# A change to a kernel

A Trainium2 kernel in Tile for eight cores. Each change is traced through the code before it is run; then its result is given, and at the end why.

## The inputs

From the reference program:

~~~python
kernel_name = 'mk_macaron_d1_jaxref_r8_2eb955'
~~~

The reference program's inputs, by name, type and shape, before any split over the cores:

~~~text
L0_attn_x: bfloat16 [4, 1024, 128]
L0_attn_Wq_down: bfloat16 [128, 1024]
L0_attn_Wk_down: bfloat16 [128, 1024]
L0_attn_Wv_down: bfloat16 [128, 1024]
L0_attn_Wq_up_c: bfloat16 [64, 4]
L0_attn_Wq_up_e: bfloat16 [64, 4]
L0_attn_Wk_up_c: bfloat16 [64, 4]
L0_attn_Wk_up_e: bfloat16 [64, 4]
L0_attn_Wv_up: bfloat16 [64, 8]
L0_attn_Wc: bfloat16 [128, 128]
L0_ffn_gate_w: bfloat16 [8, 128]
L0_ffn_gate_b: bfloat16 [8]
L0_ffn_expert_w: bfloat16 [8, 128, 128]
L0_ffn_expert_b: bfloat16 [8, 128]
~~~

## The kernel

This version passes the check below.

~~~python
import numpy as np
import ml_dtypes
import concourse.bass as bass
from concourse import mybir
F32 = mybir.dt.float32
BF = mybir.dt.bfloat16
I32 = mybir.dt.int32
HF = mybir.dt.float16
ACT = mybir.ActivationFunctionType
ALU = mybir.AluOpType
ENG = mybir.EngineType
AX = mybir.AxisListType
GROUPS = [list(range(8))]
EXP_SHIFT = -30.0
L_MIN, L_MAX = 1e-30, 1e30
SCALE = float(1.0 / np.sqrt(8.0))
def input_shard_spec():
    eight = ("core_a", "core_b", "hbm")
    return {
        "L0_attn_x": (("core_a", "core_b"), None, None),
        "L0_attn_Wq_down": (None, eight),
        "L0_attn_Wk_down": (None, eight),
        "L0_attn_Wv_down": (None, eight),
    }
def _consts():
    p = np.arange(128)
    ident = np.eye(128)
    tri = (p[None, :] >= p[:, None]).astype(np.float64)
    fold = (p[:, None] % 16 == np.arange(16)[None, :]).astype(np.float64)
    hm = ((p[:, None] % 32) // 8 == np.arange(4)[None, :]).astype(np.float64)
    emask = np.tile(p[:, None] // 16 == np.arange(8)[None, :], (1, 8)).astype(np.float64)
    return np.concatenate([ident, tri, fold, hm, emask], 1).astype(ml_dtypes.bfloat16)
def _tables():
    inv = 1.0 / 10000.0 ** (np.arange(0, 4, 2, dtype=np.float32) / 4)
    rows = np.arange(128)
    out = np.zeros((2, 128, 1026), np.float32)
    for half in range(2):
        pos = np.concatenate([np.arange(128) + 128 * t for t in (half, 3 - half, 4 + half, 7 - half)])
        ang = pos[None, :].astype(np.float32) * inv[rows % 2][:, None]
        cs = np.stack([np.cos(ang).reshape(128, 4, 128), np.sin(ang).reshape(128, 4, 128)], 2)
        cs[rows % 8 >= 4, :, 0] = 1.0
        cs[rows % 8 >= 4, :, 1] = 0.0
        out[half, :, 0:1024] = cs.reshape(128, 1024)
        out[half, :, 1024] = float(half == 1)
        out[half, :, 1025] = float(half == 0)
    return out.astype(np.float16)
def kernel(tc, ins, outs):
    nc = tc.nc
    out = outs[0]
    x_in = ins["L0_attn_x"]
    mm = nc.tensor.matmul
    dve, act, pool = nc.vector, nc.scalar, nc.gpsimd
    cst_d = nc.inline_tensor(_consts())
    tab_d = nc.inline_tensor(_tables())
    with (
        tc.sbuf_pool(name="sb", bufs=1) as sb,
        tc.sbuf_pool(name="pp", bufs=8) as pp,
        tc.psum_pool(name="ps", bufs=2) as ps,
        tc.manual_schedule(engines={ENG.PE, ENG.DVE, ENG.Activation}),
    ):
        xall = sb.tile([128, 8, 128], BF, name="xall")
        xv = x_in[0].rearrange("(t p) d -> p t d", p=128)
        cst = sb.tile([128, cst_d.shape[1]], BF, name="cst")
        tab = sb.tile([128, 1026], HF, name="tab")
        gw = sb.tile([8, 128], BF, name="gw")
        gb = sb.tile([128, 8], BF, name="gb")
        we = sb.tile([128, 8, 128], BF, name="we")
        bias = sb.tile([128, 8], BF, name="bias")
        wd = sb.tile([128, 3, 128], BF, name="wd")
        up = sb.tile([64, 2, 2, 8], BF, name="up")
        upv = sb.tile([64, 8], BF, name="upv")
        wc = sb.tile([128, 128], BF, name="wc")
        pool.memset(gb[:], 0.0)
        pool.memset(up[:], 0.0)
        warm = sb.tile([128, 512], BF, name="warm")
        dve.memset(warm[:], 0.0)
        for g in range(4):
            q = (nc.sync, nc.scalar)[g % 2]
            q.dma_start(out=xall[:, 2 * g : 2 * g + 2, :], in_=xv[:, 2 * g : 2 * g + 2, :])
        act.preload_act_table_set("natural_log_exp_and_others")
        pid = nc.partition_id(engines=[ENG.SP, ENG.DVE])
        half = pid % 2
        peer = pid // 2 * 2 + (1 - half)
        own_tiles = (half, 3 - half, 4 + half, 7 - half)
        nc.sync.dma_start(out=cst[:], in_=cst_d[:])
        nc.sync.dma_start(out=gw[:], in_=ins["L0_ffn_gate_w"][:])
        nc.sync.dma_start(out=gb[0:1, :], in_=ins["L0_ffn_gate_b"][None, :])
        nc.scalar.dma_start(out=we[:], in_=ins["L0_ffn_expert_w"].rearrange("e (j i) d -> (e j) i d", i=8))
        nc.scalar.dma_start(out=bias[:], in_=ins["L0_ffn_expert_b"].rearrange("e (j i) -> (e j) i", i=8))
        for i, w in enumerate(("L0_attn_Wk_down", "L0_attn_Wq_down", "L0_attn_Wv_down")):
            nc.sync.dma_start(out=wd[:, i, :], in_=ins[w][:])
        for a, w in enumerate(("k", "q")):
            for b, e in enumerate(("e", "c")):
                pool.dma_start(out=up[:, a, 0, 4 * b : 4 * b + 4], in_=ins[f"L0_attn_W{w}_up_{e}"][:])
        pool.dma_start(out=upv[:], in_=ins["L0_attn_Wv_up"][:])
        nc.sync.dma_start(out=tab[:], in_=tab_d[bass.ds(half, 1)].rearrange("o p f -> (o p) f"))
        nc.sync.dma_start(out=wc[:], in_=ins["L0_attn_Wc"][:])
        xp = sb.tile([128, 2, 256], BF, name="xp")
        xr = x_in[0].rearrange("(t m r) d -> t m (r d)", m=64, r=2)
        for s in range(4):
            nc.sync.dma_start(
                out=xp[64 * (s % 2) : 64 * (s % 2) + 64, s // 2, :],
                in_=xr[bass.ds(own_tiles[s], 1)].rearrange("o m f -> (o m) f"),
            )
        ident = cst[:, 0:128]
        tri = cst[:, 128:256]
        fold = cst[:, 256:272]
        hm = cst[:, 272:276]
        emask = cst[:, 276:340].rearrange("p (r e) -> p r e", e=8)
        onesb = sb.tile([128, 128], BF, name="onesb")
        pool.memset(onesb[:], 1.0)
        identh = sb.tile([128, 128], HF, name="identh")
        v = sb.tile([128, 4, 16, 9], BF, name="v")
        pool.memset(v[:], 1.0)
        for a in range(2):
            rot = up[:, a, 1, 0:4].rearrange("p (i t) -> p i t", t=2)
            se = up[:, a, 0, 0:4].rearrange("p (i t) -> p i t", t=2)
            pool.tensor_scalar(rot[:, :, 0], se[:, :, 1], -1.0, None, ALU.mult)
            pool.tensor_copy(rot[:, :, 1], se[:, :, 0])
        hmask = sb.tile([128, 4, 128], HF, name="hmask")
        pool.tensor_copy(hmask[:], hm[:, :, None].to_broadcast([128, 4, 128]))
        def bn(src, mv, t, name):
            st = sb.tile([128, 6], F32, name=f"{name}st{t}")
            dve.bn_stats(st[:], src)
            dve.bn_aggr(mv[:, t, :], st[:])
        def ln_rstd(mv, rs, a, b):
            act.activation(rs[:, a:b], mv[:, a:b, 1], ACT.Ln, bias=1e-5)
            act.activation(rs[:, a:b], rs[:, a:b], ACT.Exp, scale=-0.5)
        def ln_apply(src, mv, rs, t, xn):
            dve.tensor_scalar(xn, src, mv[:, t, 0:1], rs[:, t : t + 1], ALU.subtract, ALU.mult)
        def gate_logits(gp, xnT):
            mm(gp, onesb[:], gb[:], start=True, stop=False, skip_group_check=True)
            mm(gp, xnT, gwT[:], start=False, stop=True, skip_group_check=True)
        def send_counts(cnt, name):
            call = sb.tile([128, 8, cnt.shape[-1]], F32, name=name + "call")
            with tc.collective(replica_groups=GROUPS, shared_outs=[call[:]], sems=1) as cc:
                inc = cc.remote_dma_broadcast_einops(call[:], cnt, remote_sem=cc.sems[0], repeat="R p f -> S p R f")
                cc.wait_inc(cc.sems[0], inc, acquire=[call[:]])
            return call
        def fold_counts(call, name):
            junk = sb.tile([128, 8, 8], F32, name=name + "junk")
            tot = sb.tile([128, 1], F32, name=name + "tot")
            dve.scalar_tensor_tensor(
                junk[:], call[:, :, 0:8], 0.5 / 8192.0, emask, ALU.mult, ALU.mult, accum_out=tot[:]
            )
            cf = sb.tile([128, 16], BF, name=name + "cf")
            dve.tensor_scalar(cf[:], fold, tot[:], None, ALU.mult)
            return cf
        wps = ps.tile([128, 512], F32, tag="s", name="wps")
        for _ in range(11):
            mm(wps[:], warm[:, 0:128], warm[:], start=True, stop=True)
        xs = sb.tile([128, 4, 128], BF, name="xs")
        mv1 = sb.tile([128, 4, 2], F32, name="mv1")
        rs1 = sb.tile([128, 4], F32, name="rs1")
        xn1 = sb.tile([128, 4, 128], HF, name="xn1")
        xnT1 = sb.tile([128, 512], HF, name="xnT1")
        gwT = sb.tile([128, 8], HF, name="gwT")
        weT = sb.tile([128, 8, 128], BF, name="weT")
        st1 = [sb.tile([128, 6], F32, name=f"l1st{s}") for s in range(4)]
        def own_x(s):
            return xall[:, bass.ds(own_tiles[s], 1), :].rearrange("p o d -> p (o d)")
        for p in range(2):
            for s in (2 * p, 2 * p + 1):
                dve.bn_stats(st1[s][:], own_x(s))
            for s in (2 * p, 2 * p + 1):
                dve.bn_aggr(mv1[:, s, :], st1[s][:])
            ln_rstd(mv1, rs1, 2 * p, 2 * p + 2)
            if p == 0:
                act.copy(identh[:], ident)
        tg = ps.tile([128, 8], BF, tag="sc", name="tg")
        nc.tensor.transpose(tg[:], gw[:], ident[0:8, 0:8])
        tq1 = [ps.tile([128, 2, 128], HF, tag=f"y{h}", bufs=1, name=f"tq1{h}") for h in range(2)]
        for s in range(4):
            ln_apply(own_x(s), mv1, rs1, s, xn1[:, s, :])
        tw = [ps.tile([128, 4, 128], BF, tag="s", name="tw") for _ in range(2)]
        for g in range(2):
            for s in (2 * g, 2 * g + 1):
                nc.tensor.transpose(tq1[g][:, s % 2, :], xn1[:, s, :], identh[:])
            for i in range(4):
                nc.tensor.transpose(tw[g][:, i, :], we[:, 4 * g + i, :], ident)
            act.copy(weT[:, 4 * g : 4 * g + 4, :], tw[g][:])
        dve.tensor_copy(gwT[:], tg[:])
        for g in range(2):
            dve.tensor_copy(xnT1[:, 256 * g : 256 * g + 256], tq1[g][:].rearrange("p t d -> p (t d)"))
        for s in range(4):
            dve.tensor_copy(xs[:, s, :], own_x(s))
        gp1 = ps.tile([128, 4, 8], F32, tag="y0", bufs=1, name="gp1")
        for s in range(4):
            gate_logits(gp1[:, s, :], xnT1[:, 128 * s : 128 * s + 128])
        mx1 = sb.tile([128, 4, 8], F32, name="mx1")
        for s in range(4):
            dve.max(mx1[:, s, :], gp1[:, s, :])
        oh1 = sb.tile([128, 4, 8], BF, name="oh1")
        dve.tensor_tensor(oh1[:], gp1[:], mx1[:, :, 1:2].to_broadcast([128, 4, 8]), ALU.is_ge)
        cp1 = ps.tile([128, 8], F32, tag="sc", name="cp1")
        cnt1 = sb.tile([128, 8], F32, name="cnt1")
        R1 = sb.tile([128, 8, 512], BF, name="R1")
        ztag = [{"tag": "s"}, {"tag": "s"}, {"tag": "y1", "bufs": 1}, {"tag": "y0", "bufs": 1}]
        zps = [None] * 8
        def z_mm(i):
            zps[i] = ps.tile([128, 512], F32, name=f"zp{i}", **ztag[i % 4])
            mm(zps[i][:], weT[:, i, :], xnT1[:], start=True, stop=True)
        def z_relu(i, eng):
            z = zps[i][:]
            if eng is act:
                act.activation(R1[:, i, :], z, ACT.Relu, bias=bias[:, i : i + 1])
            else:
                dve.tensor_scalar(R1[:, i, :], z, bias[:, i : i + 1], 0.0, ALU.add, ALU.max)
        wdT = sb.tile([64, 3, 2, 128], BF, name="wdT")
        twd = ps.tile([64, 3, 2, 128], BF, tag="sc", name="twd")
        pe_ = ps.tile([128, 80], F32, tag="sc", name="pe_")
        weff1 = sb.tile([128, 80], HF, name="weff1")
        weff = sb.tile([128, 8, 80], HF, name="weff")
        z_mm(0)
        z_mm(1)
        z_mm(2)
        for s in range(4):
            mm(cp1[:], onesb[:], oh1[:, s, :], start=s == 0, stop=s == 3)
        dve.tensor_copy(cnt1[:], cp1[:])
        call1 = send_counts(cnt1[:], "c1")
        for i in range(3):
            for h in range(2):
                nc.tensor.transpose(twd[:, i, h, :], wd[:, i, 64 * h : 64 * h + 64], ident)
        z_relu(0, act)
        dve.tensor_copy(wdT[:], twd[:])
        z_mm(3)
        z_relu(1, dve)
        z_relu(2, act)
        for a in range(2):
            o = pe_[:, 32 * a : 32 * a + 32].rearrange("p (t h c) -> p h t c", t=2, h=2)
            for h in range(2):
                mm(o[:, h], wdT[:, a, h, :], up[:, a], start=True, stop=True, skip_group_check=True)
        for h in range(2):
            mm(pe_[:, 64 + 8 * h : 72 + 8 * h], wdT[:, 2, h, :], upv[:], start=True, stop=True, skip_group_check=True)
        dve.tensor_copy(weff1[:], pe_[:])
        with tc.collective(replica_groups=GROUPS, shared_outs=[weff[:]], sems=1) as cc:
            inc = cc.remote_dma_broadcast_einops(weff[:], weff1[:], remote_sem=cc.sems[0], repeat="R p f -> S p R f")
            cc.wait_inc(cc.sems[0], inc, acquire=[weff[:]])
        z_mm(4)
        z_mm(5)
        z_relu(3, act)
        z_mm(6)
        z_relu(4, dve)
        z_relu(5, act)
        z_mm(7)
        z_relu(6, dve)
        z_relu(7, act)
        cf1 = fold_counts(call1, "c1")
        x1 = sb.tile([128, 4, 128], F32, name="x1")
        mv2 = sb.tile([128, 4, 2], F32, name="mv2")
        rs2 = sb.tile([128, 4], F32, name="rs2")
        xn2 = sb.tile([128, 4, 128], HF, name="xn2")
        xnT2 = sb.tile([128, 4, 128], HF, name="xnT2")
        kq = sb.tile([128, 2, 4, 128], HF, name="kq")
        qm = [sb.tile([128, 4, 128], HF, name=f"qm{s}") for s in range(4)]
        cs = tab[:, 0:1024].rearrange("p (s a t) -> p s a t", s=4, a=2)
        wkq = sb.tile([128, 4, 8, 16], HF, name="wkq")
        def mask_queries(dst, src):
            dve.tensor_tensor(dst[:], src[:, None, :].to_broadcast([128, 4, 128]), hmask[:], ALU.mult)
        f1 = [None] * 3
        def combine1(s):
            i = min(s, 2)
            if f1[i] is None:
                kw = {"tag": f"y{i}", "bufs": 1} if i < 2 else {"tag": "s"}
                f1[i] = ps.tile([128, 1 + i // 2, 128], F32, name=f"f1{i}", **kw)
            o = f1[i][:, s - i, :].rearrange("p (j i) -> p i j", i=8)
            for i in range(8):
                mm(o[:, i, :], R1[:, i, 128 * s : 128 * s + 128], cf1[:], start=True, stop=True, skip_group_check=True)
        def add_x1(i):
            n = 1 + i // 2
            dve.tensor_tensor(x1[:, i : i + n, :], xs[:, i : i + n, :], f1[i][:], ALU.add)
        st2 = [sb.tile([128, 6], F32, name=f"l2st{s}") for s in range(4)]
        def bn2a(s):
            dve.bn_stats(st2[s][:], x1[:, s, :])
        def bn2b(s):
            dve.bn_aggr(mv2[:, s, :], st2[s][:])
        def prep(s):
            ln_apply(x1[:, s, :], mv2, rs2, s, xn2[:, s, :])
            yield
            tq = ps.tile([128, 128], HF, tag="sc", name="tq2")
            nc.tensor.transpose(tq[:], xn2[:, s, :], identh[:])
            (act.copy if s < 2 else dve.tensor_copy)(xnT2[:, s, :], tq[:])
            yield
            pj = ps.tile([128, 4, 128], F32, tag="sc", name="pj")
            for g in range(4):
                w = wkq[:, g].rearrange("p r c -> p (r c)")
                mm(pj[:, g, :], w, xnT2[:, s, :], start=True, stop=True, skip_group_check=True)
            vp = ps.tile([128, 128], F32, tag="sc", name="vp")
            mm(vp[:], xnT2[:, s, :], weff[:, :, 64:80], start=True, stop=True)
            vdst, vsrc = v[:, s, :, 0:8], vp[:].rearrange("p (h c) -> p h c", c=8)
            if s < 2:
                act.copy(vdst, vsrc)
            yield
            t4 = sb.tile([128, 2, 2, 128], HF, name=f"t4{s}")
            dve.tensor_tensor(
                t4[:],
                pj[:].rearrange("p (a b) t -> p a b t", a=2),
                cs[:, s, None, :, :].to_broadcast([128, 2, 2, 128]),
                ALU.mult,
            )
            yield
            dve.tensor_tensor(kq[:, :, s, :], t4[:, :, 0, :], t4[:, :, 1, :], ALU.add)
            if s >= 2:
                dve.tensor_copy(vdst, vsrc)
            yield
            mask_queries(qm[s], kq[:, 1, s, :])
            yield
        Y = [None, None]
        def kt(i):
            return kq[:, 0, i, :]
        def kpt(i):
            return kp[i // 2][:, 128 * (i % 2) : 128 * (i % 2) + 128]
        def scores(un):
            q, k, vv, s, diag, both, u = un
            sp = ps.tile([128, 8, 128], F32, tag="s", name="sp")
            for w in range(2):
                g = 2 * u + w
                r = slice(32 * g, 32 * g + 32)
                kw = {"tile_position": (96, 0)} if g == 3 else {}
                o = sp[:, 4 * w : 4 * w + 4, :]
                mm(o, k()[r], q[r], start=True, stop=True, **kw)
            return sp
        def expo(un, sp):
            P = pp.tile([128, 8, 128], BF, name="P")
            act.activation(P[:], sp[:], ACT.Exp, bias=EXP_SHIFT, scale=SCALE)
            return P
        def causal(un, P):
            if un[4]:
                dve.tensor_tensor(P[:], P[:], tri[:, None, :].to_broadcast([128, 8, 128]), ALU.mult)
        def values(un, P):
            q, k, vv, s, diag, both, u = un
            yb, si = s // 2, s % 2
            start = Y[yb] is None
            if start:
                Y[yb] = ps.tile([128, 2, 16, 9], F32, tag=f"y{yb}", bufs=1, name=f"Y{yb}")
            for j in range(8):
                h = 8 * u + j
                o = Y[yb][:, :, h, :] if both else Y[yb][:, si, h, :]
                mm(o, P[:, j, :], vv(h), start=start and j == 0, stop=False, skip_group_check=True)
        x2 = [sb.tile([128, 2, 128], F32, name=f"x2{g}") for g in range(2)]
        mv3 = sb.tile([128, 4, 2], F32, name="mv3")
        rs3 = sb.tile([128, 4], F32, name="rs3")
        yT = [sb.tile([128, 256], BF, name=f"yT{g}") for g in range(2)]
        ys = sb.tile([128, 4, 16, 9], F32, name="ys")
        cl = sb.tile([128, 4, 16], F32, name="cl")
        okc = sb.tile([128, 1], F32, name="okc")
        R2 = sb.tile([128, 8, 512], BF, name="R2")
        xnT3 = sb.tile([128, 512], HF, name="xnT3")
        cnt2 = [sb.tile([128, 9], F32, name=f"cnt2{s}") for s in range(4)]
        f2 = [None, None]
        def residual(g):
            kw = {"tag": "y0", "bufs": 1} if g == 0 else {"tag": "sc"}
            f2[g] = ps.tile([128, 2, 128], F32, name=f"f2{g}", **kw)
            for r in range(2):
                mm(
                    f2[g][:, r, :],
                    yT[g][:, r::2],
                    wc[:],
                    start=r == 0,
                    stop=False,
                    skip_group_check=True,
                )
            for r in range(2):
                combine_rows(g, r, R1, cf1)
        def combine_rows(g, r, R, cf):
            o = f2[g][:, r, :].rearrange("p (j i) -> p i j", i=8)
            for i in range(8):
                mm(
                    o[:, i, :],
                    R[:, i, 256 * g + r : 256 * g + 256 : 2],
                    cf[:],
                    start=False,
                    stop=R is R2,
                    skip_group_check=True,
                )
        def tail(s):
            g, si = s // 2, s % 2
            last = s == 3
            rec = sb.tile([128, 16], F32, name=f"rec{s}")
            yn = sb.tile([128, 16, 8], BF, name=f"yn{s}")
            y = ys[:, s]
            if last:
                y = Y[g][:, si]
            else:
                dve.tensor_copy(y, Y[g][:, si])
            dve.reciprocal(rec[:], y[:, :, 8])
            dve.tensor_tensor(yn[:], y[:, :, 0:8], rec[:, :, None].to_broadcast([128, 16, 8]), ALU.mult)
            if last:
                dve.tensor_copy(ys[:, s, :, 8], y[:, :, 8])
            yield
            ty = ps.tile([128, 128], BF, tag="sc", name="ty")
            nc.tensor.transpose(ty[:], yn[:].rearrange("p h c -> p (h c)"), ident)
            yTs = yT[g][:, 128 * si : 128 * si + 128]
            dve.tensor_copy(yTs, ty[:])
            yield
            ap = ps.tile([128, 128], F32, tag="sc", name="ap")
            mm(ap[:], yTs, wc[:], start=True, stop=True)
            dve.tensor_tensor(x2[g][:, si, :], x1[:, s, :], ap[:], ALU.add)
            bn(x2[g][:, si, :], mv3, s, "l3")
            yield
            if not last:
                yield
                yield
            ln_rstd(mv3, rs3, s, s + 1)
            oh = sb.tile([128, 9], BF, name=f"oh3{s}")
            if last:
                l = ys[:, :, :, 8]
                dve.tensor_scalar(cl[:], l, L_MIN, L_MAX, ALU.max, ALU.min)
                dve.scalar_tensor_tensor(cl[:], cl[:], 1.0, l, ALU.mult, ALU.is_equal, accum_out=okc[:])
            xn = sb.tile([128, 128], HF, name=f"xn3{s}")
            ln_apply(x2[g][:, si, :], mv3, rs3, s, xn[:])
            if last:
                dve.tensor_copy(oh[:, 8:9], okc[:])
            else:
                pool.memset(oh[:, 8:9], 0.0)
            yield
            tq = ps.tile([128, 128], HF, tag="sc", name="tq3")
            nc.tensor.transpose(tq[:], xn[:], identh[:])
            xnT = xnT3[:, 128 * s : 128 * s + 128]
            dve.tensor_copy(xnT, tq[:])
            yield
            gp = ps.tile([128, 8], F32, tag="sc", name="gp3")
            gate_logits(gp[:], xnT)
            mx = sb.tile([128, 8], F32, name=f"mx3{s}")
            dve.max(mx[:], gp[:])
            dve.tensor_scalar(oh[:, 0:8], gp[:], mx[:, 1:2], None, ALU.is_ge)
            yield
            cp = ps.tile([128, 9], F32, tag="sc", name="cp3")
            mm(cp[:], onesb[:], oh[:], start=True, stop=True)
            if s == 0:
                dve.tensor_copy(cnt2[0][:], cp[:])
            else:
                dve.tensor_tensor(cnt2[s][:], cnt2[s - 1][:], cp[:], ALU.add)
            yield
        def experts(i, n, s, m, tag, relu):
            kw = {"tag": "y0", "bufs": 1} if tag == "y0" else {"tag": tag}
            z = ps.tile([128, n, 128 * m], F32, name="ze", **kw)
            t = slice(128 * s, 128 * (s + m))
            for k in range(n):
                mm(z[:, k, :], weT[:, i + k, :], xnT3[:, t], start=True, stop=True, skip_group_check=True)
            for k in range(n):
                b = bias[:, i + k : i + k + 1]
                if relu is act:
                    act.activation(R2[:, i + k, t], z[:, k, :], ACT.Relu, bias=b)
                else:
                    dve.tensor_scalar(R2[:, i + k, t], z[:, k, :], b, 0.0, ALU.add, ALU.max)
        kvx = {}
        units = []
        def add(q, k, vv, s, diag=False, both=False):
            for u in range(2):
                units.append((q, k, vv, s, diag, both, u))
        def own(s, k):
            add(qm[s], lambda: kt(k), lambda h: v[:, k, h], s, diag=k == s)
        def other(s, k):
            add(qm[s], lambda: kpt(k), lambda h: vpr[k // 2][:, k % 2, h], s)
        def cross(i):
            add(qx[i], lambda: kx[i], lambda h: vx[i][:, h], 2 * i, both=True)
        qx = [sb.tile([128, 4, 128], HF, name=f"qx{i}") for i in range(2)]
        kx = [sb.tile([128, 128], HF, name=f"kx{i}") for i in range(2)]
        vx = [sb.tile([128, 16, 2, 9], BF, name=f"vx{i}") for i in range(2)]
        kp = [sb.tile([128, 256], HF, name=f"kp{i}") for i in range(2)]
        vpr = [sb.tile([128, 2, 16, 9], BF, name=f"vpr{i}") for i in range(2)]
        allk = [sb.tile([128, 8, 256], HF, name=f"allk{i}") for i in range(2)]
        allv = [sb.tile([128, 8, 288], BF, name=f"allv{i}") for i in range(2)]
        selB = tab[:, 1024:1025]
        selA = tab[:, 1025:1026]
        for s, k in ((0, 0), (1, 0), (1, 1), (2, 0), (2, 1), (2, 2)):
            own(s, k)
        cross(0)
        other(1, 0)
        other(2, 0)
        other(2, 1)
        cross(1)
        for k in range(4):
            own(3, k)
        for k in range(3):
            other(3, k)
        def exchange_kv(i):
            with tc.collective(replica_groups=GROUPS, shared_outs=[allk[i][:], allv[i][:]], sems=1) as cc:
                i1 = cc.remote_dma_broadcast_einops(
                    allk[i][:],
                    kq[:, 0, 2 * i : 2 * i + 2, :].rearrange("p s t -> p (s t)"),
                    remote_sem=cc.sems[0],
                    repeat="R p f -> S p R f",
                )
                i2 = cc.remote_dma_broadcast_einops(
                    allv[i][:],
                    v[:, 2 * i : 2 * i + 2].rearrange("p t h c -> p (t h c)"),
                    remote_sem=cc.sems[0],
                    repeat="R p f -> S p R f",
                )
                cc.wait_inc(cc.sems[0], i1 + i2, acquire=[allk[i][:], allv[i][:]])
        def cross_q(i):
            qs = sb.tile([128, 128], HF, name=f"qs{i}")
            dve.tensor_scalar(qs[:], kq[:, 1, 2 * i + 1, :], selA, None, ALU.mult)
            dve.scalar_tensor_tensor(qs[:], kq[:, 1, 2 * i, :], selB, qs[:], ALU.mult, ALU.add)
            mask_queries(qx[i], qs[:])
        def peer_kv(i):
            dve.tensor_copy(kp[i][:], allk[i][:, bass.ds(peer, 1), :].rearrange("p o f -> p (o f)"))
            dve.tensor_copy(
                vpr[i][:].rearrange("p t h c -> p (t h c)"),
                allv[i][:, bass.ds(peer, 1), :].rearrange("p o f -> p (o f)"),
            )
            dve.tensor_scalar(kx[i][:], kp[i][:, 128:256], selA, None, ALU.mult)
            dve.scalar_tensor_tensor(kx[i][:], kp[i][:, 0:128], selB, kx[i][:], ALU.mult, ALU.add)
            dve.tensor_scalar(vx[i][:, :, 0, :], vpr[i][:, 0], selB, None, ALU.mult)
            dve.tensor_scalar(vx[i][:, :, 1, :], vpr[i][:, 1], selA, None, ALU.mult)
        gens = [prep(s) for s in range(4)]
        def go(g, n=1):
            for _ in range(n):
                next(gens[g])
        for s in range(4):
            combine1(s)
        add_x1(0)
        bn2a(0)
        bn2b(0)
        ln_rstd(mv2, rs2, 0, 1)
        add_x1(1)
        bn2a(1)
        go(0)
        bn2b(1)
        ln_rstd(mv2, rs2, 1, 2)
        go(0)
        dve.tensor_copy(wkq[:], weff[:, :, 0:64].rearrange("p r (g x) -> p g r x", g=4))
        add_x1(2)
        go(0)
        go(1)
        bn2a(2)
        go(1)
        go(0)
        bn2a(3)
        go(1)
        go(0)
        bn2b(2)
        bn2b(3)
        go(0)
        ln_rstd(mv2, rs2, 2, 4)
        LAG = 3
        n = len(units)
        sps, Ps = {}, {}
        tails = []
        side = {
            0: [lambda: exchange_kv(0), lambda: go(2)],
            1: [lambda: go(2, 3), lambda: go(3)],
            2: [lambda: go(3)],
            3: [lambda: go(3, 3)],
            4: [lambda: exchange_kv(1)],
            7: [lambda: cross_q(0)],
            8: [lambda: cross_q(1)],
            9: [lambda: peer_kv(0)],
            17: [lambda: peer_kv(1)],
            35: [lambda: residual(0)],
        }
        ends = {13: (0,), 15: (1,), 21: (2,)}
        for u in range(2):
            sps[u] = scores(units[u])
        go(1)
        go(2)
        go(1, 2)
        go(2)
        go(3)
        for u in range(n):
            Ps[u] = expo(units[u], sps.pop(u))
            if u + 2 < n:
                sps[u + 2] = scores(units[u + 2])
            if u - LAG >= 0:
                values(units[u - LAG], Ps.pop(u - LAG))
            for f in side.get(u, ()):
                f()
            if u >= 2:
                causal(units[u - 2], Ps[u - 2])
            for t in list(tails):
                if next(t, "end") == "end":
                    tails.remove(t)
            if u - LAG in ends:
                tails += [tail(s) for s in ends[u - LAG]]
        for u in range(n - 2, n):
            causal(units[u], Ps[u])
        for u in range(n - LAG, n):
            values(units[u], Ps.pop(u))
        for t in tails:
            for _ in t:
                pass
        def last_tail():
            t3 = tail(3)
            for i in range(7):
                next(t3)
                for k in ((0, 1), (), (2,), (3, 4), (5,), (6, 7), ())[i]:
                    experts(k, 1, 0, 3, "s", act)
                if i == 2:
                    residual(1)
            call2 = send_counts(cnt2[3][:], "c2")
            experts(0, 4, 3, 1, "s", act)
            experts(4, 4, 3, 1, "s", dve)
            return fold_counts(call2, "c2"), call2
        def finish(cf2):
            fin = sb.tile([128, 2, 2, 128], BF, name="fin")
            every = [sb.tile([128, 8, 256], BF, name=f"every{g}") for g in range(2)]
            for g in range(2):
                for r in range(2):
                    combine_rows(g, r, R2, cf2)
                dve.tensor_tensor(
                    fin[:, g].rearrange("p r d -> p (r d)"),
                    f2[g][:].rearrange("p r d -> p (r d)"),
                    xp[:, g, :],
                    ALU.add,
                )
            with tc.collective(replica_groups=GROUPS, shared_outs=[every[0][:], every[1][:]], sems=2) as cc:
                for g in range(2):
                    inc = cc.remote_dma_broadcast_einops(
                        every[g][:],
                        fin[:, g].rearrange("p r d -> p (r d)"),
                        remote_sem=cc.sems[g],
                        repeat="R p f -> S p R f",
                    )
                for g in range(2):
                    cc.wait_inc(cc.sems[g], inc, acquire=[every[g][:]])
            ov = out.rearrange("b (t m r) d -> t m b (r d)", m=64, r=2)
            queues = (nc.sync, nc.scalar, nc.gpsimd, nc.sync)
            for g in range(2):
                ev = every[g][:].rearrange("p (b a) f -> a p b f", a=2)
                for a in range(2):
                    for si in range(2):
                        tile_i = (a, 3 - a, 4 + a, 7 - a)[2 * g + si]
                        queues[2 * a + si].dma_start(out=ov[tile_i], in_=ev[a, 64 * si : 64 * si + 64])
        cf2, call2 = last_tail()
        okn = sb.tile([1, 1], F32, name="okn")
        bad = sb.tile([1, 1], I32, name="bad")
        finish(cf2)
        dve.tensor_reduce(okn[:], call2[0:1, :, 8], AX.X, ALU.add)
        dve.tensor_scalar(bad[:], okn[:], 65535.5, None, ALU.is_lt)
        flag = nc.values_load(bad[0:1, 0:1], min_val=0, max_val=1)
        def row(g):
            return slice(32 * g, 32 * g + 32), ({"tile_position": (96, 0)} if g == 3 else {})
        with tc.If(flag > 0):
            negtri = sb.tile([128, 128], BF, name="negtri")
            dve.tensor_scalar(negtri[:], tri, 1.0, 1e30, ALU.subtract, ALU.mult)
            identf = sb.tile([128, 128], F32, name="identf")
            dve.tensor_copy(identf[:], ident)
            onesf = sb.tile([16, 128], F32, name="onesf")
            dve.memset(onesf[:], 1.0)
            ms = sb.tile([128, 6, 16], F32, name="ms")
            dve.memset(ms[:], -1e30)
            for q, k, vv, s, diag, both, u in units:
                sp = ps.tile([128, 8, 128], F32, tag="s", name="sq")
                for w in range(2):
                    r, kw = row(2 * u + w)
                    for j in range(4):
                        o = sp[:, 4 * w + j, :]
                        if diag:
                            mm(o, negtri[:], ident, start=True, stop=False, skip_group_check=True)
                        mm(o, q[r, j, :], k()[r], start=not diag, stop=True, skip_group_check=True, **kw)
                red = pp.tile([128, 8], F32, name="red")
                dve.tensor_reduce(red[:], sp[:], AX.X, ALU.max)
                mrow = ms[:, 4 + s // 2 if both else s, 8 * u : 8 * u + 8]
                dve.tensor_tensor(mrow, mrow, red[:], ALU.max)
            for i in range(2):
                cr = ms[:, 4 + i, :]
                t_ = pp.tile([128, 16], F32, name="mt")
                nb = pp.tile([128, 1], F32, name="nb")
                for sel, s in ((selB, 2 * i), (selA, 2 * i + 1)):
                    dve.tensor_scalar(nb[:], sel, 1.0, 1e30, ALU.subtract, ALU.mult)
                    dve.tensor_scalar(t_[:], cr, sel, None, ALU.mult)
                    dve.tensor_scalar(t_[:], t_[:], nb[:], None, ALU.add)
                    dve.tensor_tensor(ms[:, s, :], ms[:, s, :], t_[:], ALU.max)
                dve.tensor_scalar(cr, ms[:, 2 * i + 1, :], selA, None, ALU.mult)
                dve.scalar_tensor_tensor(cr, ms[:, 2 * i, :], selB, cr, ALU.mult, ALU.add)
            neg = sb.tile([16, 6, 16, 128], F32, name="neg")
            for i in range(6):
                mt = ps.tile([16, 128], F32, tag="sc", name="mtp")
                nc.tensor.transpose(mt[:], ms[:, i, :], identf[:])
                dve.scalar_tensor_tensor(
                    neg[:, i],
                    mt[:, None, :].to_broadcast([16, 16, 128]),
                    -1.0,
                    identf[0:16, 0:16, None].to_broadcast([16, 16, 128]),
                    ALU.mult,
                    ALU.mult,
                )
            Y[0] = Y[1] = None
            for un in units:
                q, k, vv, s, diag, both, u = un
                sp = ps.tile([128, 8, 128], F32, tag="s", name="sp")
                for w in range(2):
                    r, kw = row(2 * u + w)
                    o = sp[:, 4 * w : 4 * w + 4, :]
                    h = 8 * u + 4 * w
                    nm = neg[:, 4 + s // 2 if both else s, h : h + 4, :]
                    mm(o, onesf[:], nm, start=True, stop=False, skip_group_check=True)
                    if diag:
                        for j in range(4):
                            mm(o[:, j, :], ident, negtri[:], start=False, stop=False, skip_group_check=True)
                    mm(o, k()[r], q[r], start=False, stop=True, skip_group_check=True, **kw)
                P = pp.tile([128, 8, 128], BF, name="P")
                act.activation(P[:], sp[:], ACT.Exp, scale=SCALE)
                values(un, P)
            for s in range(3):
                for _ in tail(s):
                    pass
            residual(0)
            cf2, call2 = last_tail()
            finish(cf2)
~~~

## The check

Each version is built for the chip and then run in the instruction-level simulator with its race detector on. The run must end, and the outputs must be finite and agree with the reference within bounds. A version can fail by a data race, a semaphore race, a deadlock, NaN or inf, wrong values, a read of memory that it has not written, or a refusal by the build. The simulator fills memory that was never written with NaN and refuses most reads of bytes that still belong to an earlier tile. Tile gives a tile its slot at its first write; tiles of one tag take their slots in the order in which the code first writes them, while other ready work may be reordered; a deadlock over slots is found when the kernel is built.

## Change 1, to the kernel above

~~~diff
--- before.py
+++ after.py
@@ -11,7 +11,7 @@
 ENG = mybir.EngineType
 AX = mybir.AxisListType
 GROUPS = [list(range(8))]
-EXP_SHIFT = -30.0
+EXP_SHIFT = -66.0
 L_MIN, L_MAX = 1e-30, 1e30
 SCALE = float(1.0 / np.sqrt(8.0))
 def input_shard_spec():
~~~

### Trace

1. The diff has one hunk, and it alters one number: `EXP_SHIFT = -30.0` becomes `-66.0`. The constant is read in `expo`, as the bias of `act.activation(P[:], sp[:], ACT.Exp, bias=EXP_SHIFT, scale=SCALE)`. No tile, tag, bank, semaphore, shape or index changes. Affected by value only: P, Y, `ys`, `rec`, `cl`, `okc`, column 8 of `cnt2`, `bad`, `flag`.

2. Is the operand legal? The bias is still a float immediate to an ACTIVATE, in the position where -30.0 stood, with PSUM input and a bf16 SBUF output. The Trainium skill gives the computation as func(scale*in + bias) in fp32. `bias=1e-5` in `ln_rstd` is another arbitrary immediate. No new AP appears, so the build meets nothing different.

3. Does P still fit bf16? For a score z = SCALE*s, P = exp(z - 66). At z = 0 this is about 2.2e-29; at z = 5, 3.2e-27; at z = -5, 1.5e-31. The smallest normal bf16 is about 1.2e-38, so P stays normal down to z of about -21. bf16 has the exponent range of fp32, so relative precision is unchanged. An fp16 tile would have underflowed here, but `P = pp.tile([128, 8, 128], BF, name="P")` is bf16.

4. Does the shift cancel? `values` multiplies P by `vv(h)`, whose ninth column is 1 from `pool.memset(v[:], 1.0)`, into fp32 PSUM. Column 8 is l, the sum of P. In `tail`, `rec` = 1/l and `yn` = y[0:8]*rec. With one key at z = 0: l = 2.2e-29, rec = 4.5e28, y about 2e-29, product about 1. rec is finite in fp32 and `yn` is bf16 at ordinary size. Cross units use the same shift, and `vx` scales the ones column by selB or selA, so they add into the same l consistently. The shift cancels across own, other and cross units.

5. Is fp32 rounding of the argument harmful? At magnitude 66 the spacing is 2^-17, about 7.6e-6, which is a relative error of that order in P, far below bf16's 2^-9. The table error is relative as well.

6. Does the guard fire? `cl` clamps l to [1e-30, 1e30] and counts equality. For a row with one key, l < 1e-30 needs z < 66.0 - 69.08 reversed in sign, that is z < about -3.08. Rows with many keys sum n terms: 512 keys near z = 0 give 1.1e-26, well inside. Only early rows are exposed, row 0 in 16 heads of each batch first. The range of the weights is not printed, so whether any such z is below -3.08 cannot be settled. Both branches need tracing.

7. Guard clear: per partition `okc` = 4*16 = 64, exact in bf16. `cp3` over 128 partitions adds 8192, and eight cores make 65536. `tensor_scalar(bad[:], okn[:], 65535.5, None, ALU.is_lt)` gives 0 and the If is skipped. The outputs from the first `finish` stand, with step 4's values.

8. Guard fired: one miss gives 65535, below 65535.5, so flag = 1. Do cores diverge at the collectives inside the If? `okn` sums `call2[0:1, :, 8]`, which holds every core's count, so all cores take the same branch. The fallback does not use EXP_SHIFT: `act.activation(P[:], sp[:], ACT.Exp, scale=SCALE)` runs on scores minus the row maximum.

9. Fallback values: `negtri` is 0 or -1e30. In the max pass `mm(o, negtri[:], ident, ...)` transposes the mask to [query, key]; in the second pass `ident, negtri` leaves [key, query]. `neg` is -m on a diagonal, which `onesf` sums to -m per query. Cross rows take the selected tile's maximum through selA and selB. l is then at least about 1, `tail` normalises it, and `finish` rewrites the output. This is right arithmetic.

10. Could the first pass give NaN before the fallback? That needs l = 0 or a reciprocal overflow, at z below about -22 for the only key of a row. The normalised inputs and 1/sqrt(8) scale make that remote unless the weights are large; the printed lines do not show them.

11. Overflow: z would have to exceed 135 for l above 1e30, further off than before.

12. Ordering and counts of instructions, waits and collectives are identical in the main path, so no new race or slot cycle arises there. Whether the If body runs is the only change in flow.

13. The riskiest point is a single-key row falling below L_MIN. If it does not, step 4's `yn` closes it; if it does, the max-subtracted pass closes it. The remaining risk is a fallback run under the race detector or scores far below zero. The forecast is a pass.

Verdict before the run: it passes the check (chance of passing: 83 in 100).

### Result

The version failed with a data race.

~~~text
concourse.bass_interp.WorkerRaceCondition: Worker process crashed during simulation: 1 (exit code 1), 2 (exit code 1), 3 (exit code 1), 4 (exit code 1), 5 (exit code 1), 6 (exit code 1), 7 (exit code 1), 8 (exit code 1)
Worker 1 raised bass_rust.PsumBankConflict: PSUM bank conflict (core 0): PE WRITE(sp_1817) and the earlier PE WRITE(sp_1817) both use PSUM bank 1, partitions 0-31, and nothing orders them: the earlier instruction is PE instruction #1882 and engine PE is only synchronized with PE instructions through #1868. PSUM collision: two Tensor Engine matmuls from different row tiles (stationary operands at SBUF partitions 0 and 32, tiling mode 32x128) write the same PSUM bank quadrant (partitions 0-127 and 0-127) without ordering. The PE array runs different row tiles of one tiling mode concurrently; on  [cut]
Prior Instruction I-1824 :  PE Matmult out=[dt.float32@sp_1817_set+512:[[1024, 128], [1, 512]]] in=[dt.float32@neg_1798_set+512:[[12288, 16], [1, 512]], dt.float32@onesf_1274_set:[[128, 16], [1, 128]]] start_tensor_calc=True stop_tensor_calc=False tile_size=(32, 128) tile_position=(0, 0)  layer=timed_kernel
Current Instruction I-1829 :  PE Matmult out=[dt.float32@sp_1817_set+512:[[1024, 128], [1, 512]]] in=[dt.float16@qm0_317_set+16384:[[512, 32], [1, 512]], dt.float16@kq_316_set+32768:[[1024, 32], [1, 128]]] start_tensor_calc=False stop_tensor_calc=True tile_size=(32, 128) tile_position=(32, 0) ldweights=False  update:S[PE_88]+=12 layer=timed_kernel
Prior Instruction Traceback:
File "kernel.py", line 689, in kernel
mm(o, onesf[:], nm, start=True, stop=False, skip_group_check=True)
~~~

## Trying a fix

The message names two writes of bank 1 of `sp_1817`: the earlier, I-1824, is `mm(o, onesf[:], nm, ...)`, whose 16-partition operands put it on row tile 0 in mode 32x128; the current one, I-1829, is the key product of `qm0` and `kq` from partition 32, row tile 32, same mode. The text is cut after "on". `EXP_SHIFT = -66.0` sets it off: some row sum fell below `L_MIN`, so `flag` ran the If body. There `row(2 * u + w)` selects rows 32g while `onesf` stays at row 0, so g = 1, 2 and 3 all clash. Tile adds only queue order between them. One repair is to take the seed product off a differing 32-row tile. Spanning 128 partitions, with zeros below row 15 of `neg`, mends every g at once, and matches the max pass, whose full-height `negtri` product already preceded row-tile products unreported.

~~~diff
--- before.py
+++ after.py
@@ -638,5 +638,5 @@
             identf = sb.tile([128, 128], F32, name="identf")
             dve.tensor_copy(identf[:], ident)
-            onesf = sb.tile([16, 128], F32, name="onesf")
+            onesf = sb.tile([128, 128], F32, name="onesf")
             dve.memset(onesf[:], 1.0)
             ms = sb.tile([128, 6, 16], F32, name="ms")
@@ -666,10 +666,11 @@
                 dve.tensor_scalar(cr, ms[:, 2 * i + 1, :], selA, None, ALU.mult)
                 dve.scalar_tensor_tensor(cr, ms[:, 2 * i, :], selB, cr, ALU.mult, ALU.add)
-            neg = sb.tile([16, 6, 16, 128], F32, name="neg")
+            neg = sb.tile([128, 6, 16, 128], F32, name="neg")
+            dve.memset(neg[:], 0.0)
             for i in range(6):
                 mt = ps.tile([16, 128], F32, tag="sc", name="mtp")
                 nc.tensor.transpose(mt[:], ms[:, i, :], identf[:])
                 dve.scalar_tensor_tensor(
-                    neg[:, i],
+                    neg[0:16, i],
                     mt[:, None, :].to_broadcast([16, 16, 128]),
                     -1.0,
~~~

The seed now uses the full 128-row mode, so no two 32-row tiles write one bank. Rows 16 to 127 of `neg` are zero and add nothing. The 48 KiB per partition of `neg` was reserved on all partitions already, so space does not grow. The memset precedes the DVE writes in order. What remains is the rest of the If body, tails and repeated collectives, which the crash hid; that holds the chance below certainty. Chance of passing: 80 in 100.

The patched version passed the check.

The run confirms that the whole If body now passes with `EXP_SHIFT = -66.0` kept; the patched version was not run on a chip. It does not print l, so "some row sum fell below `L_MIN`" stays an inference. The patch cures the fault by changing the tiling mode of the seed matmul. It adds one memset. Another repair would keep the seed a 32-row product and place its operands on the row tile of the key product; that was not run.

## Why change 1 failed

The deciding rule is in the Trainium skill's PSUM page: different row tiles of one tiling mode may not write one bank quadrant at the same time, and software has to order them. TensorE queue order is not enough. Before the change the same lines stood, protected by a guard that stayed clear.

A chip is at risk too: for two such writes the skill page measured error 1004 at four or more fp32 columns, and these matmuls write 512. The reported pair belongs to a diagonal unit, with four full-height mask products between its two matmuls. The plainest exposure is the non-diagonal units, where the two matmuls are adjacent.

The trace in hindsight. Step 12 stopped short. Its "no new race or slot cycle arises there" is true of the main path, but it left the If body with "Whether the If body runs is the only change in flow". Steps 8 and 9 had followed that body for collectives and arithmetic, but did not ask whether its matmuls were ordered. The shapes of `onesf` and `neg`, beside `k()[r]` with r starting at 32, showed two row tiles in one bank.

At -30 a single key keeps l at or above 1e-30 down to z of about -39. Step 6 put the new threshold at about -3.08 and left it undecided, which was fair on magnitudes, but that made the body's legality decisive. Its "reversed in sign" is muddled wording.

Step 13 holds the false claim: "if it does, the max-subtracted pass closes it" was written without checking banks, and holds only for the patched version. It did name "a fallback run under the race detector" as a remaining risk, but forecast a pass without tracing that body for hazards.

To carry over. When a changed constant can make a rarely taken branch run, trace that branch for hazards as new code. For matmuls that write one bank, compare contraction rows and start partitions: different row tiles of one tiling mode conflict in a shared bank quadrant when nothing beyond queue order separates them, whether or not they accumulate.
